# A change to a kernel

A Trainium2 kernel in raw Bass. Each change is traced through the code before it is run; then its result is given, and at the end why.

## The inputs

From the reference program:

~~~python
kernel_name = 'mk_hybrid_d1_jaxref_r8_de7de4'
~~~

The reference program's inputs, by name, type and shape:

~~~text
L0_attn_a_x: float32 [4, 256, 512]
L0_attn_a_Wq_down: float32 [512, 64]
L0_attn_a_Wq_up: float32 [64, 512]
L0_attn_a_Wq_rope: float32 [512, 8192]
L0_attn_a_Wkv_down: float32 [512, 64]
L0_attn_a_Wk_up: float32 [64, 512]
L0_attn_a_Wv_up: float32 [64, 512]
L0_attn_a_Wk_rope: float32 [512, 64]
L0_attn_a_Wo: float32 [512, 512]
L0_attn_b_in_proj_w: float32 [18560, 512]
L0_attn_b_conv_w: float32 [10240, 1, 4]
L0_attn_b_conv_b: float32 [10240]
L0_attn_b_dt_bias: float32 [128]
L0_attn_b_A_log: float32 [128]
L0_attn_b_D: float32 [128]
L0_attn_b_norm_w: float32 [8192]
L0_attn_b_out_proj_w: float32 [512, 8192]
L0_ffn_lora_A: float32 [8, 16, 512]
L0_ffn_lora_B: float32 [8, 512, 16]
L0_ffn_W: float32 [512, 512]
L0_ffn_bias: float32 [512]
L0_ffn_lora_weights: float32 [8]
~~~

## The kernel

This version passes the check below. Parts that the changes do not touch are left out, as marked.

~~~python
import math
from contextlib import ExitStack
import concourse.bass as bass
from concourse import mybir
ds = bass.ds
F32 = mybir.dt.float32
F16 = mybir.dt.float16
BF16 = mybir.dt.bfloat16
ALU = mybir.AluOpType
ACT = mybir.ActivationFunctionType
AX = mybir.AxisListType
P = 128
TOK = 1024
TT = TOK // P
D = 512
DC = D // P
# ... lines 17 to 36 left out
def build(nc, d, out):
    with ExitStack() as ctx:
# ... lines 39 to 49 left out
        m.sem = lambda name: ctx.enter_context(nc.semaphore(name))
        m.held = m.sem("held")
        m.stage_sems = [m.sem("stage_" + n) for n in ("stats", "moments", "sd", "rstd", "recip", "normed", "turned",
# ... lines 53 to 89 left out
def attention(nc, m, d, c):
# ... lines 91 to 116 left out
    with ExitStack() as c2:
# ... lines 118 to 125 left out
        stats, moments, rstd = sb2("ln_stats0", [P, TT, 6]), sb2("ln_moments0", [P, TT, 2]), sb2("ln_rstd0", [P, TT])
# ... lines 127 to 130 left out
        tile_n = [wo[:, k, :] for k in range(DC)]
        bias_landed = sem("bias_landed")
        x_landed = [sem(f"x_landed{q}") for q in range(4)]
        set_w, set_lora = sem("set_w_landed"), sem("set_lora_landed")
        ident_ready = sem("ident_ready")
        set_turned, set_dve, set_act, lora_ready = (sem("set_" + n) for n in ("turned", "dve", "act", "lora"))
        SCALED_B, ADDED, W_COPIED, WEFF_HI = 2, 2, 0, DC
        down_landed, up_landed = sem("down_landed"), sem("up_landed")
        down_hi, down_lo = sem("down_hi"), sem("down_lo")
        rows_set, v_taken = sem("rows_set"), sem("v_taken")
        lat_ready, lat_hi, lat_lo, lat32 = (sem(f"lat_{n}") for n in ("ready", "hi", "lo", "f32"))
        c_ready, c_hi, c_lo = (sem(f"content_{n}") for n in ("ready", "hi", "lo"))
        v_ready = sem("v_ready")
        stats_done, moments_done, sd_done, rstd_done, _, normed, turned, hi_done, lo_done, *_ = m.stage_sems
        was = dict(m.stage_counts)
        for s in (stats_done, moments_done, sd_done, rstd_done, normed, turned, hi_done, lo_done):
            m.stage_counts[s] += TT
        turn_bank, down_bank, c_bank = m.bank[0:2], (m.bank[3], m.bank[2]), m.bank[4:8]
        def content_part(n):
            return n % 8 // 4, n % 4, slice(n // 8 * HALF, n // 8 * HALF + HALF)
        with nc.Block() as block:
            @block.sync
            def _(sp):
                for q in range(4):
                    sp.dma_start(m.x[:, 2 * q:2 * q + 2, :], d["L0_attn_a_x"].rearrange("b s d -> (b s) d")
                                 .rearrange("(t p) d -> p t d", p=P)[:, 2 * q:2 * q + 2, :]).then_inc(x_landed[q], 16)
                    if q == 0:
                        for w, s, at in (("Wk_rope", 0, 0), ("Wk_rope", 0, 64), ("Wq_down", 1, 0), ("Wkv_down", 1, 64)):
                            sp.dma_start(down[:, s, :, at:at + 64],
                                         d["L0_attn_a_" + w].rearrange("(c p) n -> p c n", p=P)
                                         ).then_inc(down_landed, 16)
                for s in m.stage_sems:
                    sp.sem_inc(s, 2)
                for w, i, at in (("Wq_up", 0, 0), ("Wk_up", 0, 64), ("Wv_up", 1, 64)):
                    sp.dma_start(up[at:at + 64, i, :], d["L0_attn_a_" + w]).then_inc(up_landed, 16)
                for k in range(2):
                    sp.dma_start(rope_raw[k][:, :, :], w_rope[:, :, k * P:(k + 1) * P]).then_inc(rope_landed[k], 16)
                sp.dma_start(w_raw, d["L0_ffn_W"].rearrange("(t p) d -> p t d", p=P)).then_inc(set_w, 16)
                sp.dma_start(lora_a, d["L0_ffn_lora_A"].rearrange("n r d -> (n r) d")).then_inc(set_lora, 16)
                for t in range(DC):
                    sp.dma_start(lora_b[:, t, :].rearrange("p (n r) -> p n r", n=8),
                                 d["L0_ffn_lora_B"][:, t * P:(t + 1) * P, :].rearrange("n p r -> p n r")
                                 ).then_inc(set_lora, 16)
                for n in range(8):
                    sp.dma_start(lora_w[16 * n:16 * n + 16, :],
                                 d["L0_ffn_lora_weights"][n:n + 1].partition_broadcast(16)).then_inc(set_lora, 16)
                sp.dma_start(m.bias[:, :], d["L0_ffn_bias"].partition_broadcast(P)).then_inc(bias_landed, 16)
                for at, name in ((0, "dt_bias"), (1, "A_log")):
                    sp.dma_start(m.head[:, at:at + 1], d["L0_attn_b_" + name].rearrange("(p a) -> p a", a=1)
                                 ).then_inc(m.rows_landed, 16)
                sp.dma_start(m.conv_rows[:, :], d["L0_attn_b_conv_w"].rearrange("(t p) a k -> t (p a k)", p=P)
                             ).then_inc(m.rows_landed, 16)
                sp.dma_start(m.bias_rows[:, :], d["L0_attn_b_conv_b"].rearrange("(t p) -> t p", p=P)
                             ).then_inc(m.rows_landed, 16)
                with nc.allow_non_contiguous_dma(reason="once, 128 numbers"):
                    sp.dma_start(m.skip_rows[:, :], d["L0_attn_b_D"].rearrange("(t e) -> e t", e=2)
                                 ).then_inc(m.rows_landed, 16)
                sp.wait_ge(turned, was[turned] + TT)
                sp.dma_start(wo[:, :, :], d["L0_attn_a_Wo"].rearrange("(c p) n -> p c n", p=P)).then_inc(wo_landed, 16)
                sp.wait_ge(lat_lo, 2)
                for k in range(2):
                    sp.dma_start(key_b[k][0:64, :], key_lo[:, :]).then_inc(rows_stored, 16)
                    sp.dma_start(key_m[k][0:64, :], key_a[0:64, :]).then_inc(rows_stored, 16)
                for w, rows, parts in ((0, qc_rows, (0, 1, 0)), (1, kc_rows, (0, 0, 1))):
                    for g in range(DC):
                        sp.wait_ge(c_lo, 8 + 4 * w + g + 1)
                        for s, p in enumerate(parts):
                            sp.dma_start(rows.rearrange("(g h s v) t -> g s h v t", g=DC, s=3, v=4)[g, s],
                                         content[w][p][:, g, :]).then_inc(rows_stored, 16)
                sp.wait_ge(bias_landed, 16)
            @block.gpsimd
            def _(pool):
                nc.gpsimd.memset(m.ident[:, :], 0.0).then_inc(ident_ready, 1)
                nc.gpsimd.memset(m.identb[:, :], 0.0).then_inc(ident_ready, 1)
                nc.gpsimd.memset(m.ones[:, :], 1.0)
                nc.gpsimd.memset(m.eps[:, :], EPS).then_inc(ident_ready, 1)
                pool.wait_ge(ident_ready, 3)
                for t in (m.ident, m.identb):
                    nc.gpsimd.affine_select(out=t[:, :], in_=t[:, :], compare_op=ALU.not_equal, fill=1.0,
                                            base=0, pattern=[[-1, P]], channel_multiplier=1
                                            ).then_inc(ident_ready, 1)
                nc.gpsimd.memset(m.halves[:, :], 1.0).then_inc(m.halves_set, 1)
                pool.wait_ge(m.halves_set, 1)
                nc.gpsimd.affine_select(out=m.halves[:, :], in_=m.halves[:, :], compare_op=ALU.is_ge, fill=0.0,
                                        base=0, pattern=[[1, P]], channel_multiplier=-64).then_inc(m.halves_set, 1)
# ... lines 216 to 221 stand in the diff
                for k in range(4):
                    nc.gpsimd.memset(q_b[k][64:128, :, :], 0.0).then_inc(rows_set, 1)
                pool.wait_ge(rows_set, 8)
                pool.wait_ge(set_turned, 1)
                nc.gpsimd.memset(vals[:, :, :, 4:5], 1.0).then_inc(rows_set, 1)
            @block.tensor
            def _(pe):
                def turn(t):
                    pe.wait_ge(normed, was[normed] + t + 1)
                    if t >= 2:
                        pe.wait_ge(lo_done, was[lo_done] + t - 1)
                    for c_ in range(DC):
                        last = nc.tensor.transpose(turn_bank[t % 2][:, c_ * P:(c_ + 1) * P],
                                                   tile_n[t % DC][:, c_ * P:(c_ + 1) * P], m.ident[:, :])
                    last.then_inc(turned, 1)
                def down_product(s, h):
                    pe.wait_ge(lo_done, was[lo_done] + 4 * h + 4)
                    if h:
                        pe.wait_ge(*((lat_lo, 1), (lat32, 1))[s])
                    cols = slice(h * HALF, (h + 1) * HALF)
                    passes = [ab for c_ in range(DC) for ab in split_passes(
                        down_p[0][:, s, c_, :], down_p[1][:, s, c_, :], m.xh[:, c_, cols], m.xl[:, c_, cols])]
                    for i, (a, b) in enumerate(passes):
                        last = nc.tensor.matmul(down_bank[s][:, :], a, b, start=i == 0, stop=i == len(passes) - 1)
                    last.then_inc(lat_ready, 1)
                def up_product(n):
                    w, g, cols = content_part(n)
                    pe.wait_ge(lat32, n // 8 + 1)
                    if n >= 4:
                        pe.wait_ge(c_lo, n - 3)
                    nc.tensor.matmul(c_bank[n % 4][:, :], up[64 * w:64 * w + 64, 0, g * P:(g + 1) * P],
                                     latent[64 * w:64 * w + 64, cols], start=True, stop=True).then_inc(c_ready, 1)
                pe.wait_ge(ident_ready, 5)
                for t in range(6):
                    turn(t)
                pe.wait_ge(down_lo, 1)
                down_product(1, 0)
                turn(6)
                turn(7)
                down_product(0, 0)
                pe.wait_ge(up_landed, 48)
                for n in range(4):
                    up_product(n)
                down_product(1, 1)
                for n in range(4, 8):
                    up_product(n)
                for n in range(8, 12):
                    up_product(n)
                down_product(0, 1)
                for n in range(12, 16):
                    up_product(n)
                pe.wait_ge(set_lora, 16 * (DC + 9))
                pe.wait_ge(lat_lo, 2)
                for t in range(DC):
                    last = nc.tensor.transpose(m.bank[3][:, t * P:(t + 1) * P], lora_b[:, t, :], m.ident[:, :])
                last.then_inc(set_turned, 1)
                for t in range(TT):
                    pe.wait_ge(lo_done, was[lo_done] + TT)
                    if t >= 2:
                        pe.wait_ge(v_taken, t - 1)
                    nc.tensor.matmul(turn_bank[t % 2][:, :], latent[64:128, t * P:(t + 1) * P], up[64:128, 1, :],
                                     start=True, stop=True).then_inc(v_ready, 1)
                pe.wait_ge(set_w, 16)
                for c_ in range(DC):
                    if c_ == 1:
                        pe.wait_ge(set_dve, SCALED_B)
                    if c_ >= 2:
                        pe.wait_ge(set_act, W_COPIED + c_ - 1)
                    for t in range(DC):
                        last = nc.tensor.transpose(m.bank[2 + c_ % 2][:, t * P:(t + 1) * P],
                                                   w_raw[:, t, c_ * P:(c_ + 1) * P], m.ident[:, :])
                    last.then_inc(set_turned, 1)
                pe.wait_ge(c_lo, 16)
                for c_ in range(DC):
                    nc.tensor.matmul(c_bank[c_][:, :], lora_a[:, c_ * P:(c_ + 1) * P], scaled_b,
                                     start=True, stop=True).then_inc(lora_ready, 1)
            @block.scalar
            def _(act):
                def deviation(t):
                    act.wait_ge(moments_done, was[moments_done] + t + 1)
                    nc.scalar.activation(rstd[:, t:t + 1], moments[:, t, 1:2], ACT.Sqrt, bias=m.eps[:, 0:1]
                                         ).then_inc(sd_done, 1)
                def high(t):
                    act.wait_ge(turned, was[turned] + t + 1)
                    nc.scalar.activation(m.xh[:, :, t * P:(t + 1) * P],
                                         turn_bank[t % 2][:, :].rearrange("p (c q) -> p c q", c=DC),
                                         ACT.Copy, scale=XS).then_inc(hi_done, 1)
                def take_latent(h):
                    act.wait_ge(lat_ready, 2 * h + 1)
                    nc.scalar.activation(latent[:, h * HALF:(h + 1) * HALF], down_bank[1][:, :], ACT.Copy,
                                         scale=1 / (XS * WS)).then_inc(lat32, 1)
                def take_key(h):
                    act.wait_ge(lat_ready, 2 * h + 2)
                    nc.scalar.activation(key_a[:, h * HALF:(h + 1) * HALF], down_bank[0][:, :], ACT.Copy,
                                         scale=Q_R).then_inc(lat_hi, 1)
                def content_high(n):
                    w, g, cols = content_part(n)
                    act.wait_ge(c_ready, n + 1)
                    nc.scalar.activation(content[w][0][:, g, cols], c_bank[n % 4][:, :], ACT.Copy, scale=QS
                                         ).then_inc(c_hi, 1)
                act.wait_ge(ident_ready, 3)
                for t in range(TT + 1):
                    if t < TT:
                        deviation(t)
                    if t == 2:
                        act.wait_ge(down_landed, 64)
                        nc.scalar.activation(down_p[0][:, :, :, :], down[:, :, :, :], ACT.Copy, scale=WS
                                             ).then_inc(down_hi, 1)
                    if t >= 1:
                        high(t - 1)
                take_latent(0)
                take_key(0)
                for n in range(4):
                    content_high(n)
                take_latent(1)
                for n in range(4, 12):
                    content_high(n)
                take_key(1)
                for n in range(12, 16):
                    content_high(n)
                act.wait_ge(rows_set, 9)
                for t in range(TT):
                    act.wait_ge(v_ready, t + 1)
                    nc.scalar.activation(vals[:, t, :, 0:4], turn_bank[t % 2][:, :].rearrange("p (h v) -> p h v", v=4),
                                         ACT.Copy).then_inc(v_taken, 1)
                for c_ in range(DC):
                    act.wait_ge(set_turned, c_ + 2)
                    nc.scalar.activation(weff[:, c_, :], m.bank[2 + c_ % 2][:, :], ACT.Copy).then_inc(set_act, 1)
                for c_ in range(DC):
                    act.wait_ge(set_dve, ADDED + c_ + 1)
                    nc.scalar.activation(m.weff[0][:, c_, :], weff[:, c_, :], ACT.Copy, scale=WS).then_inc(set_act, 1)
            @block.vector
            def _(dve):
                def measure(t):
                    dve.wait_ge(x_landed[t // 2], 16)
                    nc.vector.bn_stats(stats[:, t, :], m.x[:, t, :]).then_inc(stats_done, 1)
                    dve.wait_ge(stats_done, was[stats_done] + t + 1)
                    nc.vector.bn_aggr(moments[:, t, :], stats[:, t, :]).then_inc(moments_done, 1)
# ... lines 360 to 370 stand in the diff
                        m.xl[:, :, t * P:(t + 1) * P], turn_bank[t % 2][:, :].rearrange("p (c q) -> p c q", c=DC), XS,
                        m.xh[:, :, t * P:(t + 1) * P], ALU.mult, ALU.subtract).then_inc(lo_done, 1)
                def key_low(h):
                    cols = slice(h * HALF, (h + 1) * HALF)
                    dve.wait_ge(lat_hi, h + 1)
                    nc.vector.scalar_tensor_tensor(key_lo[:, cols], down_bank[0][0:64, :], Q_R, key_a[0:64, cols],
                                                   ALU.mult, ALU.subtract).then_inc(lat_lo, 1)
                def content_low(n):
                    w, g, cols = content_part(n)
                    dve.wait_ge(c_hi, n + 1)
                    nc.vector.scalar_tensor_tensor(content[w][1][:, g, cols], c_bank[n % 4][:, :], QS,
                                                   content[w][0][:, g, cols], ALU.mult, ALU.subtract
                                                   ).then_inc(c_lo, 1)
                for t in range(TT + 2):
                    if t < TT:
                        measure(t)
                    if t >= 2:
                        low(t - 2)
                    if t < TT:
                        normalise(t)
                    if t == 3:
                        dve.wait_ge(down_hi, 1)
                        nc.vector.scalar_tensor_tensor(
                            down_p[1][:, :, :, :].rearrange("p s c n -> p (s c n)"),
                            down[:, :, :, :].rearrange("p s c n -> p (s c n)"), WS,
                            down_p[0][:, :, :, :].rearrange("p s c n -> p (s c n)"), ALU.mult, ALU.subtract
                        ).then_inc(down_lo, 1)
                key_low(0)
                for n in range(12):
                    content_low(n)
                key_low(1)
                for n in range(12, 16):
                    content_low(n)
                dve.wait_ge(set_lora, 16 * (DC + 9))
                nc.vector.tensor_scalar(lora_w[:, :], lora_w[:, :], 2.0, None, ALU.mult).then_inc(set_dve, 1)
                dve.wait_ge(set_turned, 1)
                dve.wait_ge(set_dve, 1)
                nc.vector.tensor_scalar(scaled_b, m.bank[3][:, :], lora_w[:, 0:1], None, ALU.mult).then_inc(set_dve, 1)
                for c_ in range(DC):
                    dve.wait_ge(lora_ready, c_ + 1)
                    dve.wait_ge(set_act, W_COPIED + c_ + 1)
                    nc.vector.tensor_tensor(weff[:, c_, :], weff[:, c_, :], c_bank[c_][:, :], ALU.add
                                            ).then_inc(set_dve, 1)
                for c_ in range(DC):
                    dve.wait_ge(set_act, WEFF_HI + c_ + 1)
                    nc.vector.scalar_tensor_tensor(m.weff[1][:, c_, :], weff[:, c_, :], WS, m.weff[0][:, c_, :],
                                                   ALU.mult, ALU.subtract).then_inc(set_dve, 1)
    out_landed = [sem(f"out_rows_landed{k}") for k in range(2)]
    early_landed, late_landed = sem("mix_early_landed"), sem("mix_late_landed")
    stored = out_rows.rearrange("n (e b v) (h q) -> (n e) b v h q", e=2, b=2, h=2)
    def load_late(sp, sums):
        for h in range(2):
            for b in range(2):
                at = 32 * (2 * h + b)
                sp.dma_start(sums[at:at + 32, :], stored[96:P, b, 4, h]).then_inc(late_landed, 16)
        for b in range(2):
            sp.dma_start(mixed[:, DC - 1, :].rearrange("p (h b q) -> p h b q", h=2, b=2)[:, :, b, :],
                         stored[96:P, b, 0:4]).then_inc(late_landed, 16)
    def load_mixed(sp, groups, rows, landed):
        for b in range(2):
            sp.dma_start(total[rows, :].rearrange("p (h b q) -> p h b q", h=2, b=2)[:, :, b, :], stored[rows, b, 4]
                         ).then_inc(landed, 16)
            for g in groups:
                sp.dma_start(mixed[:, g, :].rearrange("p (h b q) -> p h b q", h=2, b=2)[:, :, b, :],
                             stored[32 * g:32 * g + 32, b, 0:4]).then_inc(landed, 16)
    with ExitStack() as c2:
        def sb2(n, shape, dt=F32):
            return c2.enter_context(nc.sbuf_tensor(n, shape, dt))
        rope = [[sb2(f"rope_{p}{k}", [P, DC, P], F16) for p in "hl"] for k in range(2)]
        q_p = [[sb2(f"q_{p}{k}", [P, TOK], F16) for p in "hl"] for k in range(2)]
        vals_k = [sb2(f"vals_slot{k}", [P, TT, 2, 5]) for k in range(2)]
        neg_max = [sb2(f"neg_max{k}", [P, P]) for k in range(2)]
        neg_row = [sb2(f"neg_row{k}", [16, P], F16) for k in range(2)]
        probs = [sb2(f"probs{u}", [P, 2, 256]) for u in range(8)]
        ot = [sb2(f"out_t{k}", [P, 512]) for k in range(2)]
        pair_raw, out_raw = [[sb2(f"{n}_raw{k}", [P, w, D]) for k in range(2)] for n, w in (("pair", 2), ("out", 1))]
        norm_raw, bc_raw = sb2("norm_raw", [P, 1, D]), sb2("bc_raw", [P, 1, D])
        pair_p = [w[:, :, :].rearrange("p (z s c) n -> p z s (c n)", z=2, s=2) for w in m.w_pair]
        out_p = [m.w_bc[:, 8 * k:8 * k + 8, :].rearrange("p (s c) n -> p s (c n)", s=2) for k in range(2)]
        bc_p = m.dt_w[:, :, :].rearrange("p (s c) n -> p s (c n)", s=2)
# ... lines 451 to 482 left out
        with nc.Block() as block:
# ... lines 484 to 558 left out
            def _(pool):
# ... lines 560 to 582 left out
                def cut_rows(raw, to, n, by=None):
                    if by is None:
                        nc.gpsimd.tensor_scalar(raw, raw, WS, None, ALU.mult).then_inc(cut_done, 4)
                    else:
                        nc.gpsimd.tensor_tensor(raw, raw, by, ALU.mult).then_inc(cut_done, 4)
# ... lines 588 to 592 left out
                    nc.gpsimd.tensor_tensor(to[:, 1:2, :], raw, to[:, 0:1, :], ALU.subtract).then_inc(cut_done, 4)
                def step(pr, k):
# ... lines 595 to 599 left out
                    if k % 4 == 0:
                        pool.wait_ge(norm_landed, pr * 4 + 16)
                        alone(pool, m.held)
                        nc.gpsimd.tensor_scalar(norm_raw[:, :, :], norm_raw[:, :, :], WS, None, ALU.mult
# ... lines 604 to 786 left out
            def _(dve):
                def cut_rope(pr, k):
                    dve.wait_ge(rope_hi, pr + 1)
                    nc.vector.scalar_tensor_tensor(*[t[:, :, :].rearrange("p c n -> p (c n)") for t in
                                                     (rope[k % 2][1], rope_raw[k % 2])], WS,
                                                   rope[k % 2][0][:, :, :].rearrange("p c n -> p (c n)"),
                                                   ALU.mult, ALU.subtract).then_inc(rope_split, 1)
                def queries(pr, k, h):
                    cols = slice(h * HALF, (h + 1) * HALF)
                    dve.wait_ge(q_hi, pr * 2 + h + 1)
                    nc.vector.scalar_tensor_tensor(q_p[k % 2][1][:, cols], proj_bank[h][:, :], Q_R,
                                                   q_p[k % 2][0][:, cols], ALU.mult, ALU.subtract).then_inc(q_lo, 1)
                def low_pair(pr, k):
                    dve.wait_ge(pair_hi, pr + 1)
                    nc.vector.scalar_tensor_tensor(pair_p[k % 2][:, :, 1, :], pair_raw[k % 2][:, :, :], WS,
                                                   pair_p[k % 2][:, :, 0, :], ALU.mult, ALU.subtract
# ... lines 803 to 838 left out
def between(nc, m, parts, place, wo, wo_landed, mixed, total, out_landed, early_landed, late_landed, load_late, vslot_ready):
# ... lines 840 to 847 left out
    moments = [view(TT * 2).rearrange("p (t x) -> p t x", t=TT) for s in range(2)]
    rstd = [view(TT) for s in range(2)]
    tile_n = [[view(D) for k in range(2)] for s in range(2)]
# ... lines 851 to 854 left out
    (stats_done, moments_done, sd_done, rstd_done, recip_done, normed, turned, hi_done, lo_done, product, added,
     biased) = m.stage_sems
    was = dict(m.stage_counts)
# ... lines 858 to 860 left out
    def nth(signal, s, t):
        before = min(t + 1, TT) + max(0, t - LAG) if s == 0 else min(t + LAG + 1, TT) + t + 1
        return was[signal] + before
# ... lines 864 to 868 left out
    class Rest:
# ... lines 870 to 887 left out
        def gpsimd(pool):
            for t in range(TT):
                pool.wait_ge(normed, nth(normed, 0, t))
                nc.gpsimd.tensor_tensor(m.x[:, t, :], m.x[:, t, :], m.bias[:, :], ALU.add).then_inc(biased, 1)
        @staticmethod
        def tensor(pe, st_taken, ot_taken):
# ... lines 894 to 926 left out
            def turn(s, t):
                pe.wait_ge(normed, nth(normed, s, t))
                if t >= 2:
                    pe.wait_ge(lo_done, nth(lo_done, s, t - 2))
                for c_ in range(DC):
                    last = nc.tensor.transpose(turn_bank[s][t % 2][:, c_ * P:(c_ + 1) * P],
                                               tile_n[s][t % 2][:, c_ * P:(c_ + 1) * P], m.ident[:, :])
                last.then_inc(turned, 1)
# ... lines 935 to 955 left out
            pe.wait_ge(recip_done, was[recip_done] + 4)
# ... lines 957 to 984 left out
        def scalar(act):
            def deviation(s, t):
                act.wait_ge(moments_done, nth(moments_done, s, t))
                nc.scalar.activation(rstd[s][:, t:t + 1], moments[s][:, t, 1:2], ACT.Sqrt, bias=m.eps[:, 0:1]
                                     ).then_inc(sd_done, 1)
            def high(s, t):
                act.wait_ge(turned, nth(turned, s, t))
# ... lines 992 to 1022 left out
        def vector(dve):
            def weigh(n):
# ... lines 1025 to 1027 left out
                nc.vector.tensor_tensor(mixed[:, g, cols], mixed[:, g, cols], spread_bank[n % 4][:, :], ALU.mult
# ... lines 1029 to 1033 left out
            def add_ffn(t):
                dve.wait_ge(product, nth(product, 1, t))
                dve.wait_ge(biased, was[biased] + t + 1)
                nc.vector.scalar_tensor_tensor(m.x[:, t, :], ffn_bank[t % 2][:, :], 1 / (XS * WS), m.x[:, t, :],
                                               ALU.mult, ALU.add).then_inc(added, 1)
            def measure(s, t):
# ... lines 1040 to 1042 left out
                nc.vector.bn_aggr(moments[s][:, t, :], stats[s][:, t, :]).then_inc(moments_done, 1)
            def normalise(s, t):
                dve.wait_ge(sd_done, nth(sd_done, s, t))
                nc.vector.reciprocal(rstd[s][:, t:t + 1], rstd[s][:, t:t + 1]).then_inc(rstd_done, 1)
                dve.wait_ge(rstd_done, nth(rstd_done, s, t))
                if t >= 2:
                    dve.wait_ge(turned, nth(turned, s, t - 2))
                nc.vector.tensor_scalar(tile_n[s][t % 2][:, :], m.x[:, t, :], moments[s][:, t, 0:1],
                                        rstd[s][:, t:t + 1], ALU.subtract, ALU.mult).then_inc(normed, 1)
            def low(s, t):
# ... lines 1053 to 1059 left out
                nc.vector.scalar_tensor_tensor(lo, frm, XS, hi, ALU.mult, ALU.subtract).then_inc(lo_done, 1)
# ... lines 1061 to 1084 left out
def state_space(nc, m, d, c, out):
# ... lines 1086 to 1130 left out
    var_ready, sd_done, rstd_done, out_ready, out_added = (
# ... lines 1132 to 1138 left out
    (stats_done, moments_done, ln_sd_done, ln_rstd_done, _, normed, turned, hi_done, lo_done, product, added,
     biased) = m.stage_sems
    was = m.stage_counts
# ... lines 1142 to 1155 left out
    ts_chunk0, ts_grow, ts_turned, ts_set = (
        sem("ts_" + n) for n in ("chunk0", "grow", "turned", "set"))
# ... lines 1158 to 1188 left out
    with nc.Block() as block:
        @block.sync
        def _(sp):
# ... lines 1192 to 1255 left out
            for t in range(TT):
                sp.wait_ge(added, was[added] + t + 1)
# ... lines 1258 to 1260 left out
        def _(pe):
# ... lines 1262 to 1361 left out
            def tail(g, more):
# ... lines 1363 to 1379 left out
                pe.wait_ge(rstd_done, g + 1)
# ... lines 1381 to 1409 left out
            def turn_tile(t):
                pe.wait_ge(normed, was[normed] + t + 1)
                if t >= 2:
                    pe.wait_ge(lo_done, was[lo_done] + t - 1)
# ... lines 1414 to 1416 left out
                last.then_inc(turned, 1)
            def ffn(t):
                pe.wait_ge(lo_done, was[lo_done] + t + 1)
                if t >= 2:
                    pe.wait_ge(added, was[added] + t - 1)
# ... lines 1422 to 1428 left out
        def _(act):
# ... lines 1430 to 1583 left out
            def deviation(t):
                act.wait_ge(moments_done, was[moments_done] + t + 1)
                nc.scalar.activation(ln_rstd[:, t:t + 1], ln_moments[:, t, 1:2], ACT.Sqrt, bias=m.eps[:, 0:1]
                                     ).then_inc(ln_sd_done, 1)
            def high_part(t):
                act.wait_ge(turned, was[turned] + t + 1)
                if t >= 2:
                    act.wait_ge(product, was[product] + t - 1)
# ... lines 1592 to 1595 left out
        def _(dve):
            def add_taps(g, r, z, cv, t0, h):
# ... lines 1598 to 1600 left out
                for back in (1, 2, 3):
                    if back > 1:
                        dve.wait_ge(tap_done, (cv * 2 + h) * 2 + back - 1)
                    nc.vector.scalar_tensor_tensor(acc[:, :, back:], src[:, :, 0:256 - back],
                                                   chan[:, ds(t0, 1), 3 - back], acc[:, :, back:], ALU.mult, ALU.add
                                                   ).then_inc(tap_done if back < 3 else freed(g, r, z, h)[0], 1)
            def times_dt(n, k, h):
# ... lines 1608 to 1611 left out
                nc.vector.tensor_tensor(
# ... lines 1613 to 1616 left out
                    ALU.mult).then_inc(xdt_done, 1)
            def differences(n, k, h):
# ... lines 1619 to 1621 left out
                nc.vector.tensor_tensor(a, a, at_s.unsqueeze(3).to_broadcast([P, 2, 4, P]), ALU.subtract
                                        ).then_inc(diff_done, 2)
            def skip(n, k, h):
                dve.wait_ge(y_ready, n * 4 + 2 * h + 2 + CREDIT)
                dve.wait_ge(gate_done, n * 2 - 2 + h + 1 + CREDIT)
                nc.vector.scalar_tensor_tensor(y[h][:, :], hs[k][:, h * HALF:(h + 1) * HALF],
                                               chan[:, ds(n, 1), SKIP], b_y[:, :], ALU.mult, ALU.add
                                               ).then_inc(skip_added, 1)
            def scale_off(n, k):
# ... lines 1631 to 1633 left out
                nc.vector.tensor_tensor(off_s[:, :, :].rearrange("p b l -> p (b l)"), b_x[:, :], grow_k[k][:, :],
                                        ALU.mult).then_inc(off_scaled, 1)
# ... lines 1636 to 1640 left out
            def mask_cb(g, h):
# ... lines 1642 to 1644 left out
                nc.vector.tensor_tensor(cb_diag[:, 4 * h:4 * h + 4, :],
                                        b_l[:, :].rearrange("p (t l) -> p t l", l=P),
                                        causal[:, :].unsqueeze(1).to_broadcast([P, 4, P]), ALU.mult
                                        ).then_inc(cb_taken, 1)
            def scan(t):
                cols = slice(t * P, (t + 1) * P)
                nc.vector.tensor_tensor_scan(acum[:, cols], scan_ones, a_dt[:, cols], 0.0, ALU.mult, ALU.add
                                             ).then_inc(ts_dve, 1)
            def prologue():
# ... lines 1654 to 1658 left out
                ts(slope, e_, 0.5, -1.0, ALU.mult, ALU.add).then_inc(ts_dve, 1)
                stt(lost, u_, -1.0, e_, ALU.add, ALU.subtract).then_inc(ts_dve, 1)
# ... lines 1661 to 1668 left out
                ts(a_dt, dt, neg_a, -1.0, ALU.mult, ALU.mult).then_inc(ts_dve, 1)
# ... lines 1670 to 1706 left out
            def tail(g, more):
# ... lines 1708 to 1717 left out
                nc.vector.reciprocal(rms[:, :], rms[:, :]).then_inc(rstd_done, 1)
# ... lines 1719 to 1722 left out
                for t in range(TT):
# ... lines 1724 to 1732 left out
                    nc.vector.scalar_tensor_tensor(m.x[:, t, :], b_out[t % 2][:, :], OUT_S, m.x[:, t, :],
                                                   ALU.mult, ALU.add).then_inc(out_added, 1)
# ... lines 1735 to 1746 left out
            def measure(t):
                dve.wait_ge(out_added, (GROUPS - 1) * TT + t + 1 + CREDIT)
                nc.vector.bn_stats(ln_stats[:, t, :], m.x[:, t, :]).then_inc(stats_done, 1)
                dve.wait_ge(stats_done, was[stats_done] + t + 1)
                nc.vector.bn_aggr(ln_moments[:, t, :], ln_stats[:, t, :]).then_inc(moments_done, 1)
            def normalise(t):
                dve.wait_ge(ln_sd_done, was[ln_sd_done] + t + 1)
                nc.vector.reciprocal(ln_rstd[:, t:t + 1], ln_rstd[:, t:t + 1]).then_inc(ln_rstd_done, 1)
                dve.wait_ge(ln_rstd_done, was[ln_rstd_done] + t + 1)
                if t >= 2:
                    dve.wait_ge(turned, was[turned] + t - 1)
                nc.vector.tensor_scalar(ln_tile[t % 2][:, :], m.x[:, t, :], ln_moments[:, t, 0:1],
                                        ln_rstd[:, t:t + 1], ALU.subtract, ALU.mult).then_inc(normed, 1)
            def low_part(t):
                dve.wait_ge(hi_done, was[hi_done] + t + 1)
                nc.vector.scalar_tensor_tensor(
                    ln_parts[t % 2][1].rearrange("p c q -> p (c q)"), b_turn[t % 2][:, :], XS,
                    ln_parts[t % 2][0].rearrange("p c q -> p (c q)"), ALU.mult, ALU.subtract
                ).then_inc(lo_done, 1)
            def add_ffn(t):
                dve.wait_ge(product, was[product] + t + 1)
                dve.wait_ge(biased, was[biased] + t + 1)
                nc.vector.scalar_tensor_tensor(m.x[:, t, :], b_ffn[t % 2][:, :], OUT_S, m.x[:, t, :],
                                               ALU.mult, ALU.add).then_inc(added, 1)
            def scale_tile(g, t):
# ... lines 1772 to 1774 left out
                nc.vector.tensor_tensor(gated[:, :, cols], gated[:, :, cols],
                                        b_rstd[t // 4][:, (t % 4) * P:(t % 4 + 1) * P].unsqueeze(1)
                                        .to_broadcast([P, GP, P]), ALU.mult
                                        ).then_inc(out_scaled, 1)
            def split_tile(g, t):
                dve.wait_ge(out_hi, g * TT + t + 1)
                nc.vector.scalar_tensor_tensor(gated_p[t % 2][1][:, :, :], gated[:, :, t * P:(t + 1) * P], XS,
                                               gated_p[t % 2][0][:, :, :], ALU.mult, ALU.subtract).then_inc(out_lo, 1)
            groups(dve, prologue, step, tail)
        @block.gpsimd
        def _(pool):
            def decayed_inputs(n, k):
                pool.wait_ge(xdt_done, n * 2 + 2)
                pool.wait_ge(off_ready, n - 1 + CREDIT)
                nc.gpsimd.tensor_tensor(
# ... lines 1790 to 1792 left out
                    .to_broadcast([P, NB, 2, 64]), ALU.mult).then_inc(xdec_done, 1)
            def weigh(n, k, u):
# ... lines 1795 to 1797 left out
                nc.gpsimd.tensor_tensor(g_t[u][:, :], acum_k[k][:, e, h * HALF:(h + 1) * HALF],
                                        cb_diag[:, 4 * h:4 * h + 4, :].rearrange("p t l -> p (t l)"), ALU.mult
                                        ).then_inc(g_done, 1)
            def gate_half(g, j, k, h):
# ... lines 1802 to 1806 left out
                nc.gpsimd.tensor_tensor(gated[:, ds(j, 1), cols].rearrange("p a t -> p (a t)"), y[h][:, :],
                                        gate[k][:, cols], ALU.mult).then_inc(gate_done, 1)
# ... lines 1809 to 1814 left out
            def prologue():
# ... lines 1816 to 1821 left out
                nc.gpsimd.tensor_tensor(lost, lost, slope, ALU.mult).then_inc(ts_fixed, 1)
# ... lines 1823 to 1846 left out
            def tail(g, more):
# ... lines 1848 to 1851 left out
                if not more:
                    for t in range(TT):
                        pool.wait_ge(normed, was[normed] + t + 1)
# ... lines 1855 to 1877 left out
~~~

## The check

Each version is built for the chip and then run in the instruction-level simulator with its race detector on. The run must end, and the outputs must be finite and agree with the reference within bounds. A version can fail by a data race, a semaphore race, a deadlock, NaN or inf, wrong values, a read of memory that it has not written, or a refusal by the build. The simulator fills memory that was never written with NaN and refuses most reads of bytes that still belong to an earlier tile. The race detector takes semaphore waits and drains, with what follows from them, as order. Queue order serves between TensorE's matmuls and transposes, except in the row-tile case below; on another engine it does not order a compute instruction's write after an earlier compute instruction's read, whatever the distance. It also counts as data races, when nothing orders them, two engines on one PSUM bank and 32-partition quadrant, reads included; two matmuls from different row tiles of one tiling mode into one bank and quadrant; and two Pool instructions in which different Q7 cores both read or both write the same 16 partitions, the cores being counted from each operand's start partition. A wait on an engine's compute instruction covers its earlier compute instructions. Most reads of SBUF or PSUM bytes last written under another tensor's name are refused, padding included.

## Change 1, to the kernel above

~~~diff
--- before.py
+++ after.py
@@ -216,6 +216,14 @@
                 pool.wait_ge(m.halves_set, 2)
                 nc.gpsimd.affine_select(out=m.halves[:, :], in_=m.halves[:, :], compare_op=ALU.is_ge, fill=0.0,
                                         base=63, pattern=[[-1, P]], channel_multiplier=64).then_inc(m.halves_set, 1)
+                for t in range(TT):
+                    pool.wait_ge(x_landed[t // 2], 16)
+                    pool.wait_ge(rstd_done, was[rstd_done] + t + 1)
+                    if t >= DC:
+                        pool.wait_ge(turned, was[turned] + t - DC + 1)
+                    nc.gpsimd.tensor_scalar(tile_n[t % DC], m.x[:, t, :], moments[:, t, 0:1], rstd[:, t:t + 1],
+                                            ALU.subtract, ALU.mult).then_inc(normed, 1)
+                pool.wait_ge(normed, was[normed] + TT)
                 for k in range(2):
                     nc.gpsimd.memset(key_m[k][64:128, :], 0.0).then_inc(rows_set, 1)
                     nc.gpsimd.memset(key_b[k][64:65, :], MAX_S).then_inc(rows_set, 1)
@@ -360,11 +368,6 @@
                 def normalise(t):
                     dve.wait_ge(sd_done, was[sd_done] + t + 1)
                     nc.vector.reciprocal(rstd[:, t:t + 1], rstd[:, t:t + 1]).then_inc(rstd_done, 1)
-                    dve.wait_ge(rstd_done, was[rstd_done] + t + 1)
-                    if t >= DC:
-                        dve.wait_ge(turned, was[turned] + t - DC + 1)
-                    nc.vector.tensor_scalar(tile_n[t % DC], m.x[:, t, :], moments[:, t, 0:1], rstd[:, t:t + 1],
-                                            ALU.subtract, ALU.mult).then_inc(normed, 1)
                 def low(t):
                     dve.wait_ge(hi_done, was[hi_done] + t + 1)
                     nc.vector.scalar_tensor_tensor(
~~~

### Trace

1. Hunk one adds a loop over t = 0..7 to Pool. It waits on `x_landed[t // 2]`, `rstd_done` and, from t = 4, `turned`. It then reads `m.x`, `moments` and `rstd`, writes `tile_n[t % DC]` (slices of `wo`) and increments `normed`. A wait `normed >= was + TT` follows, ahead of the key_m/key_b memsets. Hunk two removes from DVE's `normalise` the waits on `rstd_done` and `turned` and the `tensor_scalar`. The reciprocal and its increment stay.

2. Operands on Pool. All are SBUF, 128 partitions from partition 0; `sb2` defaults to F32, so both `[P,1]` scalars share a dtype. No PSUM is touched, which matters because the Trainium skill says GpSimd cannot access it. The kernel already issues `nc.gpsimd.tensor_scalar`, there with a constant. The Trainium skill does not restrict pointer scalars on Pool; subtract and mult are ordinary fp32 arithmetic. The names are all in the enclosing scope before the Block.

3. Are the Pool reads produced first? `m.x[:, t, :]` lands under `x_landed[t // 2]`: t = 0 uses q = 0 and t = 7 uses q = 3, each reaching 16. `rstd[t]` comes from the reciprocal that increments `rstd_done`. `moments[t]` is written by `bn_aggr`; ACT waits `moments_done`, increments `sd_done`, and DVE waits on that before the reciprocal. The wait at `was + t + 1` therefore covers all three.

4. Overwriting `tile_n`. Slots for t = 0..3 are first writes. At t = 4 Pool waits `turned >= was + 1`, PE's read of slot 0; at t = 7 it waits `was + 4`, the read of slot 3. The `wo` DMA waits `turned >= was + TT`, and PE's `turn(7)` waits `normed >= was + 8`. Both the reuse and the later load are closed.

5. SP adds 2 to each stage semaphore, in list order. Taking `was` as 2 (its setting is left out), can three DVE increments satisfy Pool's `rstd_done >= 3` without SP's share, now that DVE's own wait is gone? DVE runs normalise(0), normalise(1), measure(2), then low(0) before normalise(2). low(0) waits `hi_done`, hence ACT high(0), hence PE turn(0), hence `normed` from Pool t = 0, hence that same wait. DVE contributes at most 2 beforehand, so 3 needs SP.

6. The same question for `normed`. PE needs 3 at turn(0). Pool t = 2 needs `rstd_done` 5, so reciprocal(2), which follows low(0) and thus turn(0). Pool can supply only 2 before SP's 2 is in. For `turned`, PE turn(2) waits `lo_done >= was + 1`, which follows high(0), so again at most 2 come early. No wait can be met by the wrong set.

7. Deadlock. First trips: DVE reciprocal(0) feeds Pool 0, then turn(0), high(0), low(0). At t = 4, DVE does low(2) before reciprocal(4); low(2) needs turn(2), which needs Pool 2 and low(0). Pool 4 needs turn(0) only. PE stops after turn(5) for `down_lo` and `lo_done + 4`; low(3) occurs in DVE's t = 5 trip, and `down_lo` in t = 3 after an ACT copy with no Pool input. Last: Pool 7 needs turn(3) and reciprocal(7); low(5) precedes that and needs no turn after turn(5). No cycle.

8. Pool's place in its queue. `ident_ready` and `halves_set` are raised before the loop, so PE's wait for 5 and ACT's for 3 are satisfied early. The delayed memsets feed `rows_set`; the printed waits are Pool's own 8 and ACT's 9, after all latents. Nothing in the loop waits on `rows_set`.

9. Do removed DVE waits leave anything uncovered? They ordered the reciprocal before its reader, now on Pool with the same wait, and the tile reuse, moved too. PE's `normed` wait still reaches earlier DVE work through `rstd_done`. DVE's `low` still has `hi_done`.

10. Adjacent Pool work. Loop operands all start at partition 0, so each core keeps its own 16 partitions; the partition-64 memsets follow `normed >= was + TT`, so any overlap hidden in lines 118 to 130 with the loop's own accesses is ordered. Later phases increment `normed` from DVE; low(7) already depends on turn(7) and all eight Pool increments.

11. No fault was found. The riskiest new access is Pool's write of `tile_n[t % DC]` against PE's transposes, closed by `pool.wait_ge(turned, was[turned] + t - DC + 1)`; the riskiest count is `rstd_done`, closed by step 5. The forecast is a pass.

Verdict before the run: it passes the check (chance of passing: 88 in 100).

### Result

The version passed the check. It also gave the right result on a Trainium2 chip.

## Why change 1 passed

A near version failed with a data race:

~~~text
RaceCondition: Serialization hazard (Pool instruction with Q7 core 4 writing SBUF partitions 64-79 then Pool instruction with Q7 core 0 writing SBUF partitions 64-79): the earlier instruction is Pool instruction #22 and engine Pool is only synchronized with Pool instructions through #20 when the current instruction issues; two Q7 cores both reading, or both writing, the same 16 SBUF partitions at the same time can corrupt data and hang the Pool engine (seen on trn2 hardware). Make the Pool engine wait for the earlier instruction's completion before it issues the current one.
Earlier instruction:
[cut]
~~~

From that version to this one:

~~~diff
--- before.py
+++ after.py
@@ -224,4 +224,5 @@
                     nc.gpsimd.tensor_scalar(tile_n[t % DC], m.x[:, t, :], moments[:, t, 0:1], rstd[:, t:t + 1],
                                             ALU.subtract, ALU.mult).then_inc(normed, 1)
+                pool.wait_ge(normed, was[normed] + TT)
                 for k in range(2):
                     nc.gpsimd.memset(key_m[k][64:128, :], 0.0).then_inc(rows_set, 1)
~~~

The place where this could most easily break is Pool's own queue. The new loop writes `tile_n[t % DC]` from partition 0, so core 4 writes partitions 64-79. The next instruction, `memset(key_m[k][64:128, :], 0.0)`, starts at partition 64, so its core 0 writes partitions 64-79. Two cores would write the same 16 partitions although the buffers differ. The check's text and the message give this rule; the Trainium skill's GPSIMD page adds that consecutive Pool instructions are no barrier between cores.

`pool.wait_ge(normed, was[normed] + TT)` closes it. Each `tensor_scalar` adds 1, SP's 2 are in by then, and the value needs all eight.

The near version differs by that line alone and fails with core 4 then core 0 on 64-79. The message cuts the earlier instruction; #22 is likely the t = 7 `tensor_scalar`. Its wait for reciprocal(7) follows low(5), hence turn(5), hence Pool t = 5, which fits synchronization through #20, two instructions earlier.

The other orders hold too: `rstd_done` guards the scalars, `turned` the slot reuse.

The trace in hindsight. The forecast was right. Step 10 decided it: it places the partition-64 memsets behind `normed >= was + TT` and gives the loop's start as partition 0. It treats the danger as "any overlap hidden in lines 118 to 130", though; the printed start partitions 0 and 64 make the core clash without shared bytes. Step 11 is false in "The riskiest new access is Pool's write of `tile_n[t % DC]` against PE's transposes": the near version failed between Pool instructions with that `turned` wait in place. Step 7's "an ACT copy with no Pool input" is false as to queue order: the copy stands behind high(0), which waits on turn(0) and Pool t = 0; no cycle results. Its "Pool 4 needs turn(0) only" holds for the `turned` wait alone: Pool t = 4 also waits `rstd_done` for reciprocal(4), which stands behind low(2) and so turn(2); again no cycle results. Steps 5 and 6 rest on a guessed `was` of 2; the pass settles that doubt for the simulator.

To carry over. When compute work moves onto Pool, compare the start partitions of neighbouring Pool instructions: where different cores would write the same 16 partitions, look for a wait on the earlier one's completion, even if the buffers differ.
